# A change to a kernel

A Trainium2 kernel in raw Bass. Each change is traced through the code before it is run; then its result is given, and at the end why.

## The inputs

From the reference program:

~~~python
kernel_name = 'mk_recurrent_d2_jaxref_r8_3aef9d'
~~~

The reference program's inputs, by name, type and shape:

~~~text
L0_attn_hidden_states: float32 [8, 512, 128]
L0_attn_W_q: float32 [128, 128]
L0_attn_W_k: float32 [128, 128]
L0_attn_W_v: float32 [128, 128]
L0_attn_W_b: float32 [128, 4]
L0_attn_conv_w_q: float32 [128, 4]
L0_attn_conv_w_k: float32 [128, 4]
L0_attn_conv_w_v: float32 [128, 4]
L0_attn_fir_short_w: float32 [4, 32, 3]
L0_attn_fir_long_w: float32 [4, 32, 31]
L0_attn_W_fuse1: float32 [512, 256]
L0_attn_b_fuse1: float32 [256]
L0_attn_W_fuse2: float32 [256, 16]
L0_attn_b_fuse2: float32 [16]
L0_attn_others_log_tau: float32 [4]
L0_attn_norm_w: float32 [32]
L0_attn_W_o: float32 [128, 128]
L0_ffn_gate_w: float32 [128, 8]
L0_ffn_gate_b: float32 [8]
L0_ffn_w1: float32 [8, 128, 512]
L0_ffn_b1: float32 [8, 512]
L0_ffn_w2: float32 [8, 512, 128]
L0_ffn_b2: float32 [8, 128]
L0_ffn_ws1: float32 [128, 512]
L0_ffn_bs1: float32 [512]
L0_ffn_ws2: float32 [512, 128]
L0_ffn_bs2: float32 [128]
L1_attn_Wq: float32 [128, 128]
L1_attn_bq: float32 [128]
L1_attn_Wk: float32 [128, 128]
L1_attn_bk: float32 [128]
L1_ffn_bn_gamma: float32 [128]
L1_ffn_bn_beta: float32 [128]
L1_ffn_w_q: float32 [2048, 128]
L1_ffn_keys_p: float32 [8, 32, 2, 128]
L1_ffn_down: float32 [8192, 128]
L1_ffn_up: float32 [8192, 128]
~~~

## The kernel

This version passes the check below. Parts that the changes do not touch are left out, as marked.

~~~python
from contextlib import ExitStack
import numpy as np
import concourse.bass as bass
from concourse import mybir
F32 = mybir.dt.float32
U32 = mybir.dt.uint32
I32 = mybir.dt.int32
ALU = mybir.AluOpType
ACT = mybir.ActivationFunctionType
AX = mybir.AxisListType
NB, L, D = 8, 512, 128
TOK = NB * L
P = 128
TPB = L // P
NT = TOK // P
H, DK = 4, 32
C = 32
NCH = L // C
ITEMS = NB * NCH
PADV = 30
VW = PADV + L
E, HID = 8, 512
NX = E + 1
MB = HID // P
MT = 2
TT = MT * P
NTL = (2 * TOK + E * (TT - 1)) // TT
NTH = TOK // TT
# ... lines 29 to 34 stand in the diff
EB = NE // P
EPS = 1e-5
MIN_FLOOR, MAX_FLOOR = 0.01, 0.1
CREDIT = 2
def shape_constants():
# ... lines 40 to 42 left out
    parts = [
# ... lines 44 to 51 stand in the diff
        np.broadcast_to(np.tile(np.arange(NTH) * TT, E)[None, :], (P, E * NTH)),
        np.broadcast_to((np.arange(E)[None, :] < np.arange(E)[:, None]).reshape(1, E * E), (P, E * E)),
        np.broadcast_to(np.repeat(np.arange(NTL), E)[None, :], (P, NTL * E)),
# ... lines 55 to 61 stand in the diff
SMALLS, SMALL = {}, 0
for _n, _w in (("cw", 12), ("fs", 3), ("fl", 31), ("bf1", 2), ("nw", 1), ("b1", NX * MB), ("bq", 1), ("bk", 1),
# ... lines 64 to 66 left out
def gated_two_layer_kernel(nc, a, out):
    ctx = ExitStack()
    with ctx:
# ... lines 70 to 73 left out
        con = sb("con", [P, NCONST])
# ... lines 75 to 88 left out
        acc = sb("acc", [P, NT, D])
# ... lines 90 to 95 left out
        RA = sb("RA", [P, NT * D])
        RK = sb("RK", [P, ITEMS * 2 * C])
        RV = sb("RV", [P, NB * VW])
        RF = sb("RF", [P, 2 * TOK])
        RW = sb("RW", [P, 2 * NX * HID])
        RH = sb("RH", [P, 2 * MB * L])
        RP = sb("RP", [P, H * 16 * 16])
        RT = sb("RT", [P, 2 * L])
        RS = sb("RS", [P, 3 * NB * C])
        beta_it = sb("beta_it", [P, H, C])
        gl = sb("gl", [P, NT, E])
        banks = ctx.enter_context(nc.psum_tensor("bank", [P, 8 * 512], F32))
        pb = [banks[:, i * 512:(i + 1) * 512] for i in range(8)]
# ... lines 109 to 114 stand in the diff
        def col(name, n=None):
# ... lines 116 to 119 left out
        dT = RA[:, :].rearrange("p (b l) -> p b l", b=NB)
        kq = RK[:, :].rearrange("p (n s c) -> p n s c", s=2, c=C)
# ... lines 122 to 133 left out
        xg = RH[:, 2048:3072].rearrange("p (r q d) -> p r q d", r=EWN, q=MT)
        xgT = RH[:, 3072:3584].rearrange("p (r l) -> p r l", r=2)
        yE = RH[:, 3584:4096].rearrange("p (r q d) -> p r q d", r=2, q=MT)
        eb2 = eb2_t[:, :].rearrange("p (k d) -> p k d", k=EWN)
# ... lines 138 to 144 stand in the diff
        def S(name):
            if name not in s:
                s[name] = sem(name)
            return s[name]
        block = ctx.enter_context(nc.Block())
        x_d = a["x"].rearrange("(b q p) d -> b p q d", p=P, q=TPB)
        out_d = out.rearrange("(b q p) d -> b p q d", p=P, q=TPB)
# ... lines 152 to 158 stand in the diff
                b = pair * 2
# ... lines 160 to 183 left out
        kt = RT[:, :].rearrange("p (r n c) -> p r n c", r=2, n=NCH)
        cst = RA[:, 0:2 * NCH * 3 * C].rearrange("p (r n s c) -> p r n s c", r=2, n=NCH, s=3)
        blocks4 = blocks.rearrange("p (h c) -> p h c", h=H)
        vtok = vT[:, :, PADV:VW]
# ... lines 188 to 204 stand in the diff
        TH = TPB * H
        others = RH[:, 6 * L:6 * L + 3 * TH].rearrange("p (t h c) -> p t h c", h=H, c=3)
        osum, pval, pscale = (RH[:, 6 * L + k * TH:6 * L + (k + 1) * TH].rearrange("p (t h) -> p t h", h=H)
# ... lines 208 to 219 left out
        FIRS = [("s", 0), ("l", 0), ("s", 1), ("l", 1), ("s", 2)] + [("l", k) for k in range(2, 31)]
        FB = 13
# ... lines 222 to 230 stand in the diff
            body(NB, 0, False, True, True, False)
            body(NB + 1, 1, False, False, True, False)
        HP = 2
        diag = RA[:, :].rearrange("p (h x) -> p h x", h=H)[:, :, 0:C * C:C + 1]
        def substitute(eng, hs, done, prod_at, k0):
# ... lines 236 to 257 stand in the diff
            parts = len(loaded)
            for k in range(parts):
                dve.wait_ge(S(loaded[k]), 16)
                with dve.Fori(k * NB // parts, (k + 1) * NB // parts) as b:
# ... lines 262 to 676 left out
        def _(sp):
# ... lines 678 to 715 left out
            def tile_next(j):
                if j + EWN < NTL:
                    sp.wait_ge(S("ye_mm"), j + 1)
                    expert_of(j + EWN)
                    weights_in(j + EWN)
                if j + EWN < NTL:
                    sp.wait_ge(S("xt_mm"), j + 1)
                    sp.wait_ge(S(f"ld_xg{j % 2}"), 16 * ((j + 2) // 2 + 1))
                    rows_in(j + EWN)
                sp.wait_ge(S("ye_ready"), j + 1)
                sp.dma_start(ys_d[j * TT:(j + 1) * TT].rearrange("(q p) d -> p q d", p=P), yE[:, j % 2]).then_inc(S(f"ys_out{j % 2}"), 16)
            def chunk_out(b):
                r = b % 2
                sp.wait_ge(S("gram_v"), (b + 1) * TPB + TPB)
# ... lines 730 to 736 stand in the diff
                    sp.wait_ge(S("scattered"), 16 * 2 * NT)
                    for j in range(EWN):
# ... lines 739 to 742 left out
# ... lines 743 to 772 stand in the diff
                sp.dma_start(xr, x_d[bass.ds(b, 1)].squeeze(0)).then_inc(S("ld_xr"), 16)
            sync_layer1(sp)
        @block.gpsimd
        def _(pool):
# ... lines 777 to 779 left out
            pool.memset(RS[:, :], 0.0).then_inc(S("zeros"), 1)
# ... lines 781 to 789 left out
            for b in range(NB):
                for q in range(TPB):
                    pool.wait_ge(S("nrm_done"), b + 1 + CREDIT)
                    pool.wait_ge(S("gram_mm"), b * TPB + (q + 1))
                    pool.tensor_tensor(
                        KX[:, q % 2].rearrange("p n (h c) -> p n h c", h=H),
                        kq[:, b * NCH + q * 4:b * NCH + q * 4 + 4, 0, :].unsqueeze(2).to_broadcast([P, 4, H, C]),
                        blocks4.unsqueeze(1).to_broadcast([P, 4, H, C]), ALU.mult).then_inc(S("kx_ready"), 1)
# ... lines 798 to 817 stand in the diff
                    pool.wait_ge(S("mixed"), 4 * (n - 3))
# ... lines 819 to 826 stand in the diff
                    pool.wait_ge(S("ys_out0"), 16 * ((NTL + 1) // 2))
                    pool.wait_ge(S("ys_out1"), 16 * (NTL // 2))
# ... lines 829 to 836 stand in the diff
                pool.tensor_tensor(mC[:, 0], mC[:, 0], mC[:, 1], ALU.add).then_inc(S("fz_add"), 1)
# ... lines 838 to 851 stand in the diff
            pe.sem_inc(S("nrm_half"), 2 * CREDIT)
            pe.wait_ge(S("ld_const"), 80)
            for b0 in range(0, NB, 2):
                for r in range(2):
                    pe.wait_ge(S("xn_ready"), b0 + (r + 1))
                    pe.wait_ge(S("xT_ready"), b0 + (r + 1))
# ... lines 858 to 862 left out
            with pe.Fori(0, NB // 2) as pair:
                b0 = pair * 2
# ... lines 865 to 907 left out
            def body(b, r, conv_on, norm_on, products_on, experts_on):
# ... lines 909 to 940 left out
            pe.wait_ge(S("ha_ready"), NB * MB + 2)
            pe.wait_ge(S("ya_out"), NB + CREDIT)
            def rows_turn(j, bank):
# ... lines 944 to 951 stand in the diff
            def tile_hidden(j, b0):
                pe.wait_ge(S(f"ld_ew{j % EWN}"), 64 * (j // EWN + 1))
                pe.wait_ge(S("xt_ready"), j + 1)
                for m in range(MB):
                    if j >= 1:
                        ahead = 2 if j < NTB else 1
                        if j >= ahead:
                            pe.wait_ge(S("he_ready"), (j - ahead) * MB + 2 * (m // 2) + 2)
# ... lines 960 to 962 left out
            def tile_out(j, bank):
                pe.wait_ge(S("he_ready"), (j + 1) * MB)
                if j >= 1:
                    pe.wait_ge(S("ye_ready"), j)
                for q in range(MT):
                    y = bank[:, q * P:(q + 1) * P]
                    pe.matmul(y, ones[0:1, :], eb2[:, j % EWN, :], start=True, stop=False)
                    for m in range(MB):
                        mm = pe.matmul(y, hE[:, h_slot(j), m, q * P:(q + 1) * P], ew2[:, j % EWN, m, :],
                                       start=False, stop=(m == MB - 1))
                mm.then_inc(S("ye_mm"), 1)
            rows_turn(0, pb[6])
            for j in range(NTB):
                if j + 1 < NTB:
                    rows_turn(j + 1, pb[6])
                tile_hidden(j, 2 * (j % 2))
# ... lines 979 to 1026 stand in the diff
                    if k % 3 == 0:
                        rows_turn(j, pb[5])
# ... lines 1029 to 1048 stand in the diff
                    mm = pe.matmul(pb[m][:, :], wf1[:, k, m * P:(m + 1) * P], srcs[k], start=(k == 0), stop=(k == 3))
# ... lines 1050 to 1076 left out
            def body(b, r, gate, paths_on, out_on, _):
                if gate:
                    fuse_hidden(b, 0)
                if out_on:
                    mean_square(b - 2)
                if gate:
                    fuse_hidden(b, 1)
                if paths_on:
                    path_weights(b - 1, 1 - r)
                if gate:
# ... lines 1087 to 1093 stand in the diff
        def _(act):
            act.sem_inc(S("xT_ready"), CREDIT)
            act.sem_inc(S("beta_done"), CREDIT)
# ... lines 1097 to 1106 stand in the diff
            act.sem_inc(S("fz_rt"), 1)
# ... lines 1108 to 1110 left out
            with act.Fori(0, NB // 2) as pair:
                b0 = pair * 2
# ... lines 1113 to 1153 left out
            def nrm_root(b, r):
                act.wait_ge(S("nrm_done"), b + CREDIT)
                for k in range(2):
                    act.wait_ge(S("nrm_half"), 2 * b + (k + 1 + 2 * CREDIT))
                    op = act.activation(rn[:, k * L:(k + 1) * L], pb[(7, 2)[k]][:, :], ACT.Sqrt, bias=eps6)
                op.then_inc(S("nrm_rt"), 1)
            def kv_copy(b, r):
                act.wait_ge(S("k_turned"), b + 1)
                act.wait_ge(S("nrm_done"), b + 1 + CREDIT)
                act.sem_inc(S("mark"), 1)
# ... lines 1164 to 1174 stand in the diff
                if experts_on:
                    hidden(b)
                if isinstance(b, int) and b == 0:
                    act.wait_ge(S("topk"), 7)
                    act.activation(tw[:, 2, :], tw[:, 2, :], ACT.Exp).then_inc(S("top_e"), 1)
                if products_on:
                    kv_copy(b - 2, r)
                if norm_on:
                    nrm_root(b - 1, 1 - r)
                if experts_on:
                    shared_back(b, r)
# ... lines 1186 to 1192 stand in the diff
                if j >= 2:
# ... lines 1194 to 1200 stand in the diff
                for m in range(MB):
                    act.wait_ge(S("he_mm"), j * MB + 2 * (m // 2) + 2)
                    act.activation(hE[:, h_slot(j), m, :], pb[b0 + m // 2][:, (m % 2) * TT:(m % 2 + 1) * TT],
                                   ACT.Gelu, bias=eb1[:, j % EWN, m:m + 1]).then_inc(S("he_ready"), 1)
            def tile_back(j, bank):
                act.wait_ge(S("ye_mm"), j + 1)
                if j >= 2:
                    act.wait_ge(S(f"ys_out{j % 2}"), 16 * (j // 2))
                act.activation(yE[:, j % 2].rearrange("p q d -> p (q d)"), bank[:, 0:TT],
                               ACT.Copy).then_inc(S("ye_ready"), 1)
            act.wait_ge(S("ya_mm"), NB + 1)
            rows_back(0, pb[6])
            for j in range(NTB):
                if j + 1 < NTB:
                    rows_back(j + 1, pb[6])
                tile_hidden(j, 2 * (j % 2))
# ... lines 1217 to 1229 stand in the diff
                    if k % 3 == 0:
                        rows_back(j, pb[5])
# ... lines 1232 to 1257 stand in the diff
                if m == 0:
                    act.wait_ge(S("fl_mm"), b + 1)
                act.activation(hidT[:, r, m, :], pb[m][:, :], ACT.Gelu, bias=col("bf1", m)).then_inc(S("fh_ready"), 1)
            def exponentials(b):
                act.wait_ge(S("fg"), b * FG + 3)
                act.activation(others, others, ACT.Exp).then_inc(S("fg_e"), 1)
                act.activation(pval, lg[:, bass.ds(b * TPB, TPB), :, 3], ACT.Exp, scale=-1.0).then_inc(S("fg_e"), 1)
            def path_spread(b, r):
                act.wait_ge(S("pg_ready"), b + 1)
                act.wait_ge(S("fp_mm"), b + 1)
                act.activation(
                    Pst[:, r].rearrange("p q c (h d) -> p (q c h) d", h=H),
                    PG[:, bass.ds(b * TPB, TPB)].rearrange("p t c h -> p (t c h)").unsqueeze(2).to_broadcast([P, 64, DK]),
                    ACT.Copy).then_inc(S("fp_ready"), 1)
# ... lines 1272 to 1275 left out
            def root(b):
# ... lines 1277 to 1282 stand in the diff
                if out_on:
                    squares(b - 2, r)
                if gate:
                    fuse_gelu(b, r, 0)
                if out_on:
                    root(b - 2)
                if paths_on:
                    path_spread(b - 1, 1 - r)
# ... lines 1291 to 1299 stand in the diff
            dve.sem_inc(S("gl_done"), CREDIT)
            dve.sem_inc(S("conv_tap"), CONVC)
            dve.sem_inc(S("nrm_done"), CREDIT)
# ... lines 1303 to 1311 stand in the diff
# ... lines 1312 to 1315 left out
            dve.wait_ge(S("xn_turned"), CREDIT)
# ... lines 1317 to 1321 left out
            with dve.Fori(0, NB // 2) as pair:
                b0 = pair * 2
# ... lines 1324 to 1365 left out
            def taps(b, r):
                dve.wait_ge(S("conv_evac"), b + 1 + CREDIT)
                dve.wait_ge(S("silu_done"), b + 1)
                for k in range(4):
                    for c3 in range(3):
                        tap, src, dst = col("cw", c3 * 4 + k), pads[:, r, c3, k:k + L], cacc[:, r, c3, :]
# ... lines 1372 to 1377 left out
            def nrm_apply(b, r):
# ... lines 1379 to 1381 left out
# ... lines 1382 to 1391 stand in the diff
                    dve.wait_ge(S("gram_mm"), b * TPB + (q + 1 + CREDIT))
                    bank = pb[(3, 6, 5, 3)[q]][:, 0:8 * C].rearrange("p (n c) -> p n c", n=4)
                    dve.tensor_tensor(cst[:, r, q * 4:q * 4 + 4, 0:2, :].rearrange("p n s c -> p n (s c)"),
                                      bank[:, :, 0:2 * C], masks.unsqueeze(1).to_broadcast([P, 4, 2 * C]),
                                      ALU.mult).then_inc(S("gram_v"), 1)
            def route():
# ... lines 1398 to 1415 left out
                for k in range(5):
                    d = 1 << k
                    src, dst = run[1 - k % 2], run[k % 2]
# ... lines 1419 to 1452 left out
            def body(b, r, conv_on, norm_on, products_on, experts_on):
                if conv_on:
                    taps(b, r)
                if isinstance(b, int) and b == 0:
                    route()
                if products_on:
                    turn(b - 2, r)
                    mask_products(b - 2, r)
                if norm_on:
                    nrm_apply(b - 1, 1 - r)
# ... lines 1463 to 1473 left out
            def early_taps(b):
                at = {}
                for done in range(FA):
                    kind, k = FIRS[done]
                    final_tap = kind not in [x[0] for x in FIRS[done + 1:FA]]
                    part = pb[5 if kind == "s" else 7][:, :]
                    dst = (firs if kind == "s" else firl)[:, b, :] if final_tap else part
                    off = PADV - 2 + k if kind == "s" else k
                    src = vT[:, b, off:off + L]
# ... lines 1483 to 1490 left out
                    op.then_inc(S("fir"), 1)
# ... lines 1492 to 1496 left out
            substitute(dve, slice(HP, H), S("subst_v"), RT[:, 0:(H - HP) * 256], 0)
# ... lines 1498 to 1509 stand in the diff
                for j in range(first, first + count):
                    if j > 0:
                        dve.wait_ge(S("fir"), FA * NB + n * FB + j)
                    elif half:
                        dve.wait_ge(S("fir"), FA * NB + (n - NB + 1) * FB)
                    k = FIRS[FA + half * FB + j][1]
                    dve.scalar_tensor_tensor(dst, vT[:, b, k:k + L], col("fl", k), dst,
                                             ALU.mult, ALU.add).then_inc(S("fir"), 1)
            def mix(n):
                dve.wait_ge(S(f"y_back{n % 4}"), 64 * (n // 4 + 1))
                for k in range(2):
                    for q in range(2):
# ... lines 1522 to 1548 stand in the diff
                tiles = bass.ds(b * TPB, TPB)
                dve.wait_ge(S("fl_mm"), b + 1 + CREDIT)
# ... lines 1551 to 1608 left out
            def body(b, r, gate, paths_on, out_on, _):
                if paths_on:
                    gate_weights(b - 1)
                if out_on:
                    rms_norm(b - 2, r)
                if paths_on:
                    weigh(b - 1)
# ... lines 1616 to 1625 stand in the diff
# ... lines 1626 to 1654 left out
~~~

## The check

Each version is built for the chip and then run in the instruction-level simulator with its race detector on. The run must end, and the outputs must be finite and agree with the reference within bounds. A version can fail by a data race, a semaphore race, a deadlock, NaN or inf, wrong values, a read of memory that it has not written, or a refusal by the build. The simulator fills memory that was never written with NaN and refuses most reads of bytes that still belong to an earlier tile.

## Change 1, to the kernel above

~~~diff
--- before.py
+++ after.py
@@ -29,6 +29,7 @@
 EWN = 4
 SCAT0 = 24
 NTB = 23
+ONE_SLOT = NTB - 4
 ROUTED = 25
 PH, NK, PK = 8, 32, 8
 NE = NK * NK
@@ -44,8 +45,9 @@
         p == c,
         p // C == c // C,
         np.ones((P, P)),
-        -1.0 * (i > p % C),
+        -1.0 * (i < p % C),
         i >= p % C,
+        i == p % C,
         np.broadcast_to(np.arange(E)[None, :] - E, (P, E)),
         np.full((P, 1), 1e-6), np.full((P, 1), EPS),
         p < c,
@@ -55,7 +57,8 @@
     ]
     return np.ascontiguousarray(np.concatenate([np.asarray(x, np.float32) for x in parts], 1))
 O_ID, O_BLK, O_ONE, O_GRAM, O_LOC = 0, P, 2 * P, 3 * P, 3 * P + C
-O_IOTA = O_LOC + C
+O_EYE = O_LOC + C
+O_IOTA = O_EYE + C
 O_E6, O_E5, NCONST = O_IOTA + E, O_IOTA + E + 1, O_IOTA + E + 2
 O_THR, O_LESS, O_TILE = P, P + E * NTH, P + E * NTH + E * E
 NROUTE = O_TILE + NTL * E
@@ -109,6 +112,7 @@
         ident = con[:, O_ID:O_ID + P]
         blocks = con[:, O_BLK:O_BLK + P]
         ones = con[:, O_ONE:O_ONE + P]
+        eye = con[:, O_EYE:O_EYE + C]
         iota_e = con[:, O_IOTA:O_IOTA + E]
         eps6 = con[:, O_E6:O_E6 + 1]
         eps5 = con[:, O_E5:O_E5 + 1]
@@ -138,7 +142,7 @@
         beta_d = nc.dram_tensor("beta_d", (H, ITEMS, C), F32, kind="Internal").ap()
         gram_d = nc.dram_tensor("gram_d", (ITEMS, H, C, C), F32, kind="Internal").ap()
         inv_d = nc.dram_tensor("inv_d", (ITEMS, H, C, C), F32, kind="Internal").ap()
-        lv_d = nc.dram_tensor("lv_d", (P, ITEMS, 2, C), F32, kind="Internal").ap()
+        klv_d = nc.dram_tensor("klv_d", (P, ITEMS, 3, C), F32, kind="Internal").ap()
         xs_d = nc.dram_tensor("xs_d", (NTL * TT, D), F32, kind="Internal").ap()
         ys_d = nc.dram_tensor("ys_d", (NTL * TT, D), F32, kind="Internal").ap()
         s = {}
@@ -152,7 +156,7 @@
         def seq(b, n=L):
             return bass.ds(b * n, n)
         def h_slot(j):
-            return j % 2 if j < NTB else 0
+            return j % 2 if j < ONE_SLOT else 0
         def staggered(eng, lead, follow):
             lead(0, 0)
             with eng.Fori(0, (NB - 2) // 2) as pair:
@@ -188,17 +192,18 @@
         tw = scal[:, 0:4 * NT].rearrange("p (n t) -> p n t", n=4)
         itau = scal[:, 4 * NT:4 * NT + H]
         SW = NB * P
-        Wn = RW[:, 0:SW].rearrange("p (b c) -> p b c", b=NB)
-        Kb = RW[:, SW:3 * SW].rearrange("p (r b c) -> p r b c", r=2, b=NB)
-        Ub = RW[:, 3 * SW:4 * SW].rearrange("p (b c) -> p b c", b=NB)
-        yg = RW[:, 4 * SW:8 * SW].rearrange("p (s q k d) -> p s q k d", s=8, q=2, k=2)
+        Kb = RW[:, 0:2 * SW].rearrange("p (r b c) -> p r b c", r=2, b=NB)
+        Vb = RW[:, 2 * SW:4 * SW].rearrange("p (r b c) -> p r b c", r=2, b=NB)
+        yg = [RW[:, 4 * SW:8 * SW].rearrange("p (s q k d) -> p s q k d", s=8, q=2, k=2),
+              RK[:, 0:4 * SW].rearrange("p (s q k d) -> p s q k d", s=8, q=2, k=2)]
         Gb = [x.rearrange("p (b c) -> p b c", b=NB) for x in (RT[:, :], RW[:, 8 * SW:9 * SW])]
-        lv = RH[:, 1024:2048].rearrange("p (r b s c) -> p r b s c", r=2, b=NB, s=2)
+        kl = RH[:, 1024:2048].rearrange("p (r b x) -> p r b x", r=2, b=NB)
         Sb = RP[:, 0:SW].rearrange("p (b c) -> p b c", b=NB)
-        U4 = RS[:, 0:NB * C].rearrange("p (b c) -> p b c", b=NB)
-        S4 = RS[:, NB * C:2 * NB * C].rearrange("p (b c) -> p b c", b=NB)
+        Mb = RS[:, 0:2 * NB * C].rearrange("p (b x) -> p b x", b=NB)
+        St = RS[:, 2 * NB * C:].rearrange("p (b c) -> p b c", b=NB)
         kq5 = RK[:, :].rearrange("p (b n s c) -> p b n s c", b=NB, n=NCH, s=2)
-        zero = RS[:, 2 * NB * C:]
+        tr_ps, m_ps = (pb[k][:, :].rearrange("p (b x) -> p b x", b=NB) for k in (2, 3))
+        so_ps = [pb[k][:, :].rearrange("p (b x) -> p b x", b=NB) for k in (6, 4)]
         hidT = RH[:, 0:4 * L].rearrange("p (r m l) -> p r m l", r=2, m=2)
         lg = RH[:, 4 * L:5 * L].rearrange("p (t h c) -> p t h c", t=NT, h=H)
         PG = RH[:, 5 * L:6 * L].rearrange("p (t c h) -> p t c h", t=NT, c=4)
@@ -222,9 +227,16 @@
         FA = len(FIRS) - FB * NCH // NB
         EARLY = 3
         LATE = 13
-        def over_stages(eng, body):
+        TAIL = [[NTB + k // 3 for k in range(4 * n, 4 * n + 4) if k % 3 == 2 and NTB + k // 3 < NTL] for n in range(NCH)]
+        def over_stages(eng, body, flat=False):
             body(0, 0, True, False, False, True)
             body(1, 1, True, True, False, True)
+            if flat:
+                for b in range(2, NB):
+                    body(b, b % 2, True, True, True, True)
+                body(NB, 0, False, True, True, False)
+                body(NB + 1, 1, False, False, True, False)
+                return
             with eng.Fori(1, NB // 2) as pair:
                 for r in range(2):
                     body(pair * 2 + r, r, True, True, True, True)
@@ -236,22 +248,22 @@
             n_h = hs.stop - hs.start
             rows_of = att[:, hs]
             scale = beta_it[:, hs, :]
-            eng.tensor_tensor(rows_of, rows_of, scale.unsqueeze(2).to_broadcast([P, n_h, C, C]),
+            eng.tensor_tensor(rows_of, rows_of, scale.unsqueeze(3).to_broadcast([P, n_h, C, C]),
                               ALU.mult).then_inc(done, 1)
             for j in range(1, C - 1):
                 n = C - 1 - j
-                prod = prod_at[:, 0:n_h * j * n].rearrange("p (h k i) -> p h k i", h=n_h, k=j)
+                prod = prod_at[:, 0:n_h * j * n].rearrange("p (h i k) -> p h i k", h=n_h, k=j)
                 eng.wait_ge(done, k0 + 2 * j - 1)
-                eng.tensor_tensor(prod, rows_of[:, :, j, j + 1:C].unsqueeze(2).to_broadcast([P, n_h, j, n]),
-                                  rows_of[:, :, 0:j, j].unsqueeze(3).to_broadcast([P, n_h, j, n]),
+                eng.tensor_tensor(prod, rows_of[:, :, j + 1:C, j].unsqueeze(3).to_broadcast([P, n_h, n, j]),
+                                  rows_of[:, :, j, 0:j].unsqueeze(2).to_broadcast([P, n_h, n, j]),
                                   ALU.mult).then_inc(done, 1)
                 eng.wait_ge(done, k0 + 2 * j)
-                eng.tensor_tensor(rows_of[:, :, 0:j, j + 1:C], rows_of[:, :, 0:j, j + 1:C], prod,
+                eng.tensor_tensor(rows_of[:, :, j + 1:C, 0:j], rows_of[:, :, j + 1:C, 0:j], prod,
                                   ALU.add).then_inc(done, 1)
             eng.wait_ge(done, k0 + 2 * C - 3)
             eng.tensor_scalar(diag[:, hs], diag[:, hs], 1.0, None, ALU.add).then_inc(done, 1)
             eng.wait_ge(done, k0 + 2 * C - 2)
-            eng.tensor_tensor(rows_of, rows_of, scale.unsqueeze(3).to_broadcast([P, n_h, C, C]),
+            eng.tensor_tensor(rows_of, rows_of, scale.unsqueeze(2).to_broadcast([P, n_h, C, C]),
                               ALU.mult).then_inc(S("inv_ready"), 1)
         def moments(dve, x, sems, loaded):
             v, var, std, done = sems
@@ -730,7 +742,9 @@
                 sp.wait_ge(S("v_turned"), (b + 1) * TPB + TPB)
                 sp.dma_start(gram_d[b * NCH:(b + 1) * NCH].rearrange("n h j i -> (h j) n i"),
                              cst[:, r, :, 0, :]).then_inc(S(f"cst_out{r}"), 16)
-                sp.dma_start(lv_d[:, b * NCH:(b + 1) * NCH], cst[:, r, :, 1:3, :]).then_inc(S(f"cst_out{r}"), 16)
+                sp.dma_start(klv_d[:, b * NCH:(b + 1) * NCH, 1:3, :], cst[:, r, :, 1:3, :]).then_inc(S(f"cst_out{r}"), 16)
+                sp.wait_ge(S("k_turned"), b + 1 + CREDIT)
+                sp.dma_start(klv_d[:, b * NCH:(b + 1) * NCH, 0, :], kt[:, r]).then_inc(S(f"cst_out{r}"), 16)
             for b in range(NB):
                 if b == NB - 1:
                     sp.wait_ge(S("route"), ROUTED)
@@ -743,30 +757,41 @@
                         weights_in(j)
                 chunk_out(b)
             for r in range(2):
-                sp.wait_ge(S(f"cst_out{r}"), 16 * NB + 32)
-            sp.wait_ge(S("k_turned"), NB + CREDIT)
+                sp.wait_ge(S(f"cst_out{r}"), 24 * NB + 48)
             sp.dma_start(att[:, :, :, :], gram_d).then_inc(S("ld_att"), 16)
-            for j in range(NTB):
-                tile_next(j)
-            sp.wait_ge(S("inv_out"), 16)
-            sp.wait_ge(S("scan_zero"), 3)
-            inv_n = inv_d.rearrange("(b n) h j i -> n h j b i", b=NB)
-            lv_n = lv_d.rearrange("p (b n) s c -> p b n s c", b=NB)
-            def chunk_in(n, r):
-                sp.wait_ge(S("sc_u"), n + 1)
+            inv_n = inv_d.rearrange("(b n) h i j -> n h i b j", b=NB)
+            klv_n = klv_d.rearrange("p (b n) s c -> n p b s c", b=NB)
+            def keys_in(n, r):
+                sp.dma_start(kl[:, r].rearrange("p b (s c) -> p b s c", s=2), klv_n[n, :, :, 0:2]).then_inc(S(f"ld_lv{r}"), 16)
+            def values_in(n, r):
+                for h in range(H):
+                    sp.dma_start(Vb[h * C:(h + 1) * C, r, :, h * C:(h + 1) * C],
+                                 klv_n[n, h * C:(h + 1) * C, :, 2]).then_inc(S(f"ld_vs{r}"), 16)
+            def inverse_in(n, r):
                 for h in range(H):
                     sp.dma_start(Gb[r][h * C:(h + 1) * C, :, h * C:(h + 1) * C],
                                  inv_n[n, h]).then_inc(S(f"ld_g{r}"), 16)
-                sp.wait_ge(S("sc_o"), n + 1)
-                sp.dma_start(lv[:, r], lv_n[:, :, n]).then_inc(S(f"ld_lv{r}"), 16)
-            chunk_in(0, 0)
-            chunk_in(1, 1)
-            for n in range(NCH):
-                for k in range(4 * n, 4 * n + 4):
-                    if k % 4 == 3 and n + 2 < NCH:
-                        chunk_in(n + 2, n % 2)
-                    if k % 3 == 2 and NTB + k // 3 < NTL:
-                        tile_next(NTB + k // 3)
+            for j in range(NTB):
+                tile_next(j)
+                if j == 2:
+                    sp.wait_ge(S("scan_zero"), 3)
+                    values_in(0, 0)
+                    values_in(1, 1)
+                if j == ONE_SLOT - 1:
+                    keys_in(0, 0)
+                    keys_in(1, 1)
+            sp.wait_ge(S("inv_out"), 16)
+            for n in range(2, NCH + 1):
+                if n < NCH:
+                    sp.wait_ge(S("sc_m"), n - 1)
+                    inverse_in(n, n % 2)
+                    sp.wait_ge(S("sc_k"), n - 1)
+                    keys_in(n, n % 2)
+                if n >= 3:
+                    sp.wait_ge(S("sc_kv"), n - 2)
+                    values_in(n - 1, (n - 1) % 2)
+                for k in TAIL[n - 2]:
+                    tile_next(k)
             sp.wait_ge(S("sc_o"), NCH + CREDIT)
             with sp.Fori(0, NB) as b:
                 sp.wait_ge(S("x1_done"), b + 1)
@@ -798,20 +823,32 @@
                     n = SCAT0 + 2 * (b * TPB + q)
                     for m in range(n, min(n + 2, 2 * NT)):
                         scatter(m)
+            pool.wait_ge(S("nrm_done"), NB + CREDIT)
+            pool.wait_ge(S("nrm_half"), 2 * NB + 2 * CREDIT)
+            pool.memset(Vb[:, 0], 0.0).then_inc(S("scan_zero"), 1)
+            pool.memset(Vb[:, 1], 0.0).then_inc(S("scan_zero"), 1)
+            pool.memset(Gb[1], 0.0).then_inc(S("scan_zero"), 1)
             pool.wait_ge(S("ld_att"), 16)
             pool.wait_ge(S("beta_in"), 16)
             substitute(pool, slice(0, HP), S("subst"), RP[:, 0:HP * 256], 0)
             pool.wait_ge(S("inv_ready"), 2)
             pool.dma_start(inv_d, att[:, :, :, :]).then_inc(S("inv_out"), 16)
-            pool.wait_ge(S("gram_a"), NB + CREDIT)
             pool.memset(Gb[0], 0.0).then_inc(S("scan_zero"), 1)
-            pool.memset(Gb[1], 0.0).then_inc(S("scan_zero"), 1)
-            pool.memset(zero, 0.0).then_inc(S("scan_zero"), 1)
+            pool.wait_ge(S("scan_zero"), 4)
+            pool.wait_ge(S("inv_out"), 16)
+            inv_n = inv_d.rearrange("(b n) h i j -> n h i b j", b=NB)
+            for n in range(2):
+                for h in range(H):
+                    pool.dma_start(Gb[n][h * C:(h + 1) * C, :, h * C:(h + 1) * C],
+                                   inv_n[n, h]).then_inc(S("inv_out"), 16)
+                pool.wait_ge(S("inv_out"), 16 + 64 * (n + 1))
             def keys_spread(n):
-                pool.wait_ge(S("sc_s"), n + 1)
+                pool.wait_ge(S(f"ld_lv{n % 2}"), 16 * (n // 2 + 1))
+                if n >= 2:
+                    pool.wait_ge(S("sc_kv"), n - 1)
                 pool.tensor_tensor(
                     Kb[:, n % 2].rearrange("p b (h c) -> p b h c", h=H),
-                    kq5[:, :, n:n + 1, 0, :].to_broadcast([P, NB, H, C]),
+                    kl[:, n % 2, :, 0:C].unsqueeze(2).to_broadcast([P, NB, H, C]),
                     blocks4.unsqueeze(1).to_broadcast([P, NB, H, C]), ALU.mult).then_inc(S("sc_k"), 1)
             def gathers(n):
                 if n >= 4:
@@ -819,8 +856,9 @@
                 for q in range(2):
                     for k in range(2):
                         col_ = k * NT + 2 * n + q
-                        pool.indirect_dma_start(yg[:, n % 8, q, k, :], None, ys_d,
+                        pool.indirect_dma_start(yg[n // 8][:, n % 8, q, k, :], None, ys_d,
                                                 bass.IndirectOffsetOnAxis(ap=slot[:, col_:col_ + 1], axis=0)).then_inc(S(f"y_back{n % 4}"), 16)
+            pool.wait_ge(S("ya_mm"), NB + 1)
             for n in range(NCH):
                 keys_spread(n)
                 if n == LATE:
@@ -829,8 +867,9 @@
                 if n >= LATE:
                     gathers(2 * (n - LATE))
                     gathers(2 * (n - LATE) + 1)
-            for n in range(2 * (NCH - LATE), NCH):
+            for n in range(2 * (NCH - LATE), 8):
                 gathers(n)
+            pool.wait_ge(S("sc_o"), NCH + CREDIT)
             def fuse_sum(b, r):
                 pool.wait_ge(S("fz_mul"), 4 * (b + 1) + 1)
                 pool.wait_ge(S("fz_n"), b + 1)
@@ -838,14 +877,15 @@
                 pool.tensor_tensor(mC[:, 2], mC[:, 2], mC[:, 3], ALU.add).then_inc(S("fz_add"), 1)
                 pool.wait_ge(S("fz_add"), 3 * b + 2 + 3)
                 pool.tensor_tensor(oT[:, r], mC[:, 0], mC[:, 2], ALU.add).then_inc(S("fz_add"), 1)
-            with pool.Fori(0, NB // 2) as pair:
-                b0 = pair * 2
-                for r in range(2):
-                    fuse_sum(b0 + r, r)
+            for b in range(NB):
+                if b < 4:
+                    gathers(8 + 2 * b)
+                    gathers(9 + 2 * b)
+                fuse_sum(b, b % 2)
             pool_layer1(pool)
         @block.tensor
         def _(pe):
-            for n in ("xn_turned", "gate_mm", "gram_mm", "fl_mm", "fp_mm", "sc_u", "sc_s", "sc_o"):
+            for n in ("xn_turned", "gate_mm", "gram_mm", "fl_mm", "fp_mm", "sc_o"):
                 pe.sem_inc(S(n), CREDIT)
             for n in ("ya_mm", "fz_ms", "fz_wo"):
                 pe.sem_inc(S(n), 1)
@@ -944,8 +984,6 @@
                 pe.wait_ge(S(f"ld_xg{j % 2}"), 16 * (j // 2 + 1))
                 if j >= 1:
                     pe.wait_ge(S("xt_ready"), j)
-                    if j >= NTB:
-                        pe.wait_ge(S("ye_ready"), j)
                 for q in range(MT):
                     mm = pe.transpose(bank[:, q * P:(q + 1) * P], xg[:, j % EWN, q, :], ident)
                 mm.then_inc(S("xt_mm"), 1)
@@ -979,48 +1017,41 @@
                 if j > 0:
                     tile_out(j - 1, pb[4])
             tile_out(NTB - 1, pb[4])
-            pe.wait_ge(S("he_ready"), MB * NTB)
-            pe.wait_ge(S("xt_ready"), NTB)
-            pe.wait_ge(S("ye_ready"), NTB)
-            pe.wait_ge(S("scan_zero"), 3)
-            pe.wait_ge(S("fir"), FA * NB)
-            pe.matmul(pb[7][:, 0:NB * C], blocks, zero, start=True, stop=False, skip_group_check=True)
-            def step_w(n, r):
+            def step_m(n, r):
+                if n < 2:
+                    pe.wait_ge(S("inv_out"), 16 + 64 * (n + 1))
+                else:
+                    pe.wait_ge(S(f"ld_g{r}"), 64 * (n // 2))
+                pe.wait_ge(S(f"ld_lv{r}"), 16 * (n // 2 + 1))
+                if n > 0:
+                    pe.wait_ge(S("sc_mb"), n)
+                for b in range(NB):
+                    mm = pe.matmul(m_ps[:, b, :], Gb[r][:, b, :], kl[:, r, b, :], start=True, stop=True)
+                mm.then_inc(S("sc_m"), 1)
+            def step_kv(n, r):
+                pe.wait_ge(S("sc_mb"), n + 1)
                 pe.wait_ge(S("sc_k"), n + 1)
-                pe.wait_ge(S(f"ld_g{r}"), 64 * (n // 2 + 1))
-                pe.wait_ge(S("sc_wn"), n + 1)
+                if n > 0:
+                    pe.wait_ge(S("sc_tr"), n)
                 for b in range(NB):
-                    mm = pe.matmul(pb[2 + b // 4][:, (b % 4) * P:(b % 4 + 1) * P], Kb[:, r, b, :], Gb[r][:, b, :],
-                                   start=True, stop=True)
-                mm.then_inc(S("sc_w"), 1)
-            def step_u(n, r):
-                pe.wait_ge(S(f"ld_lv{r}"), 16 * (n // 2 + 1))
-                pe.wait_ge(S("sc_u4"), n + 1)
+                    mm = pe.matmul(tr_ps[:, b, :], Kb[:, r, b, :], Mb[:, b, :], start=True, stop=True)
+                mm.then_inc(S("sc_km"), 1)
+                pe.wait_ge(S(f"ld_vs{r}"), 64 * (n // 2 + 1))
+                if n >= 2:
+                    pe.wait_ge(S("sc_oe"), n - 1 + CREDIT)
+                    pe.wait_ge(S("sc_sb"), 2 * n - 1)
                 for b in range(NB):
-                    if b == 0:
-                        pe.wait_ge(S("sc_wn"), n + 2)
-                        pe.wait_ge(S("sc_s4"), n + 1)
-                    o = pb[6][:, b * C:(b + 1) * C]
-                    pe.matmul(o, Gb[r][:, b, :], lv[:, r, b, 1, :], start=True, stop=False)
-                    mm = pe.matmul(o, Wn[:, b, :], S4[:, b, :], start=False, stop=True)
-                mm.then_inc(S("sc_u"), 1)
-            def step_s(n, r):
-                pe.wait_ge(S("sc_u4"), n + 2)
+                    mm = pe.matmul(so_ps[r][:, b, :], Vb[:, r, b, :], Mb[:, b, :], start=(b == 0), stop=False,
+                                   skip_group_check=True)
+                mm.then_inc(S("sc_kv"), 1)
+            def step_so(n, r):
+                pe.wait_ge(S("sc_sb"), 2 * n + 1)
+                pe.wait_ge(S("sc_tr"), n + 1)
                 for b in range(NB):
-                    mm = pe.matmul(pb[7][:, b * C:(b + 1) * C], Kb[:, r, b, :], U4[:, b, :],
-                                   start=False, stop=False, skip_group_check=True)
-                mm.then_inc(S("sc_s"), 1)
-            def step_o(n, r):
-                pe.wait_ge(S("sc_ub"), n + 2)
-                pe.wait_ge(S("sc_sb"), n + 1)
-                pe.wait_ge(S("sc_oe"), n + CREDIT)
-                for b in range(NB):
-                    o = pb[4][:, b * C:(b + 1) * C]
-                    pe.matmul(o, Sb[:, b, :], kq5[:, b, n, 1, :],
-                              start=True, stop=False)
-                    mm = pe.matmul(o, Ub[:, b, :], lv[:, r, b, 0, :], start=False, stop=True)
+                    mm = pe.matmul(so_ps[r][:, b, :], Sb[:, b, :],
+                                   kq5[:, b, n].rearrange("p s c -> p (s c)"), start=False, stop=(b == NB - 1),
+                                   skip_group_check=True)
                 mm.then_inc(S("sc_o"), 1)
-            step_w(0, 0)
             def tile_part(k):
                 j = NTB + k // 3
                 if j < NTL:
@@ -1029,20 +1060,29 @@
                     elif k % 3 == 1:
                         tile_hidden(j, 0)
                     else:
-                        tile_out(j, pb[5])
+                        tile_out(j, pb[7])
+            pe.wait_ge(S("he_ready"), MB * NTB)
+            step_m(0, 0)
+            pe.wait_ge(S("xt_ready"), NTB)
+            step_kv(0, 0)
+            step_m(1, 1)
+            pe.wait_ge(S("ye_ready"), NTB)
+            pe.wait_ge(S("fir"), FA * NB)
             for n in range(NCH):
-                step_u(n, n % 2)
+                r = n % 2
+                step_so(n, r)
                 tile_part(4 * n)
                 if n + 1 < NCH:
-                    step_w(n + 1, 1 - n % 2)
+                    step_kv(n + 1, 1 - r)
                 tile_part(4 * n + 1)
-                step_s(n, n % 2)
+                if n + 2 < NCH:
+                    step_m(n + 2, r)
                 tile_part(4 * n + 2)
-                step_o(n, n % 2)
                 tile_part(4 * n + 3)
             pe.wait_ge(S("sc_oe"), NCH + CREDIT)
             def fuse_hidden(b, m):
                 pe.wait_ge(S("fh_ready"), 2 * b + (m + 1))
+                pe.wait_ge(S("fir"), b * FB + (FA * NB + 9 * FB))
                 srcs = [xT[:, seq(b)], firs[:, bass.ds(b, 1), :].squeeze(1), firl[:, bass.ds(b, 1), :].squeeze(1),
                         dT[:, bass.ds(b, 1), :].squeeze(1)]
                 for k in range(4):
@@ -1087,7 +1127,6 @@
                     fuse_logits(b, r)
                 if out_on:
                     project_out(b - 2)
-            pe.wait_ge(S("sc_s4"), NCH + 1)
             over_stages(pe, body)
             tensor_layer1(pe)
         @block.scalar
@@ -1097,10 +1136,7 @@
             act.sem_inc(S("conv_evac"), CREDIT)
             act.sem_inc(S("silu_done"), CREDIT)
             act.sem_inc(S("nrm_rt"), CREDIT)
-            act.sem_inc(S("gram_a"), CREDIT)
             act.sem_inc(S("ya_out"), CREDIT)
-            act.sem_inc(S("sc_wn"), 1)
-            act.sem_inc(S("sc_u4"), 1)
             act.sem_inc(S("sc_oe"), CREDIT)
             act.sem_inc(S("ha_ready"), 2)
             act.sem_inc(S("fh_ready"), CREDIT)
@@ -1164,11 +1200,11 @@
                 act.activation(kv_in[r][:, 0], kq[:, bass.ds(b * NCH, NCH), 0, :], ACT.Copy)
                 act.activation(kv_in[r][:, 1].rearrange("p n c -> p (n c)"), vtok[:, bass.ds(b, 1), :].squeeze(1),
                                ACT.Copy).then_inc(S("kv_in"), 1)
-            def keys_back(b, r):
+            def eye_in(b):
                 act.wait_ge(S("gram_mm"), (b + 1) * TPB + CREDIT)
-                act.wait_ge(S("k_turned"), b + 1 + CREDIT)
                 act.sem_inc(S("mark"), 1)
-                act.activation(kq[:, bass.ds(b * NCH, NCH), 0, :], kt[:, r], ACT.Copy).then_inc(S("gram_a"), 1)
+                act.activation(kq[:, bass.ds(b * NCH, NCH), 0, :], eye.unsqueeze(1).to_broadcast([P, NCH, C]),
+                               ACT.Copy).then_inc(S("eye_in"), 1)
             def body(b, r, conv_on, norm_on, products_on, experts_on):
                 if conv_on:
                     conv_in(b, r)
@@ -1186,7 +1222,7 @@
                 if conv_on:
                     conv_out(b, r)
                 if products_on:
-                    keys_back(b - 2, r)
+                    eye_in(b - 2)
             over_stages(act, body)
             def rows_back(j, bank):
                 act.wait_ge(S("xt_mm"), j + 1)
@@ -1194,7 +1230,7 @@
                     act.wait_ge(S("he_mm"), (j - 1) * MB)
                 act.activation(xgT[:, j % 2, :], bank[:, 0:TT], ACT.Copy).then_inc(S("xt_ready"), 1)
             def tile_hidden(j, b0):
-                if j >= NTB:
+                if j >= ONE_SLOT:
                     act.wait_ge(S("ye_mm"), j)
                 elif j >= 2:
                     act.wait_ge(S("ye_mm"), j - 1)
@@ -1217,13 +1253,6 @@
                 if j > 0:
                     tile_back(j - 1, pb[4])
             tile_back(NTB - 1, pb[4])
-            def weights_back(n):
-                act.wait_ge(S("sc_w"), n + 1)
-                act.wait_ge(S("sc_u"), n + CREDIT)
-                for k in range(2):
-                    op = act.activation(Wn[:, 4 * k:4 * k + 4, :].rearrange("p b c -> p (b c)"), pb[2 + k][:, :],
-                                        ACT.Copy, scale=-1.0)
-                op.then_inc(S("sc_wn"), 1)
             def tile_part(k):
                 j = NTB + k // 3
                 if j < NTL:
@@ -1232,26 +1261,24 @@
                     elif k % 3 == 1:
                         tile_hidden(j, 0)
                     else:
-                        tile_back(j, pb[5])
-            weights_back(0)
+                        tile_back(j, pb[7])
+            def m_back(n):
+                act.wait_ge(S("sc_m"), n + 1)
+                if n > 0:
+                    act.wait_ge(S("sc_kv"), n)
+                act.activation(Mb.rearrange("p b x -> p (b x)"), pb[3][:, :], ACT.Copy).then_inc(S("sc_mb"), 1)
+            m_back(0)
+            m_back(1)
             for n in range(NCH):
-                act.wait_ge(S("sc_u"), n + 1 + CREDIT)
-                act.wait_ge(S("sc_s"), n + CREDIT)
-                act.wait_ge(S("sc_ub"), n + 1)
-                act.activation(U4.rearrange("p b c -> p (b c)"), pb[6][:, 0:NB * C], ACT.Copy).then_inc(S("sc_u4"), 1)
+                act.wait_ge(S("sc_o"), n + 1 + CREDIT)
+                act.activation(dT[:, :, n * C:(n + 1) * C], so_ps[n % 2][:, :, C:2 * C],
+                               ACT.Copy).then_inc(S("sc_oe"), 1)
                 tile_part(4 * n)
-                if n + 1 < NCH:
-                    weights_back(n + 1)
                 tile_part(4 * n + 1)
-                act.wait_ge(S("sc_s"), n + 1 + CREDIT)
-                act.wait_ge(S("sc_sb"), n + 1)
-                act.activation(S4.rearrange("p b c -> p (b c)"), pb[7][:, 0:NB * C], ACT.Copy).then_inc(S("sc_s4"), 1)
+                if n + 2 < NCH:
+                    m_back(n + 2)
                 tile_part(4 * n + 2)
-                act.wait_ge(S("sc_o"), n + 1 + CREDIT)
-                act.activation(dT[:, :, n * C:(n + 1) * C], pb[4][:, 0:NB * C].rearrange("p (b c) -> p b c", b=NB),
-                               ACT.Copy).then_inc(S("sc_oe"), 1)
                 tile_part(4 * n + 3)
-            act.wait_ge(S("sc_sb"), NCH)
             act.activation(itau, rows[:, 16:20], ACT.Exp, scale=-1.0).then_inc(S("itau"), 1)
             def fuse_gelu(b, r, m):
                 act.wait_ge(S("fh_mm"), 2 * b + (m + 1))
@@ -1277,6 +1304,10 @@
                 act.wait_ge(S("fz_ms"), b + 2)
                 act.wait_ge(S("fz_n"), b + 2)
                 act.activation(rr, pb[7][:, :], ACT.Sqrt, scale=1.0 / DK, bias=eps5).then_inc(S("fz_rt"), 1)
+            def gate_half(k):
+                act.wait_ge(S("mixed"), (k + 1) * NT)
+                half = acc[:, k * (NT // 2):(k + 1) * (NT // 2), :]
+                act.activation(half, half, ACT.Silu).then_inc(S("g_ready"), 1)
             def body(b, r, gate, paths_on, out_on, _):
                 if paths_on:
                     exponentials(b - 1)
@@ -1291,9 +1322,10 @@
                 if gate:
                     fuse_gelu(b, r, 1)
                 if isinstance(b, int) and b == 1:
-                    act.wait_ge(S("mixed"), 2 * NT)
-                    act.activation(acc[:, :, :], acc[:, :, :], ACT.Silu).then_inc(S("g_ready"), 1)
-            over_stages(act, body)
+                    gate_half(0)
+                if isinstance(b, int) and b == 5:
+                    gate_half(1)
+            over_stages(act, body, flat=True)
             scalar_layer1(act)
         @block.vector
         def _(dve):
@@ -1303,9 +1335,8 @@
             dve.sem_inc(S("gram_v"), TPB)
             dve.sem_inc(S("v_turned"), TPB)
             dve.sem_inc(S("k_turned"), CREDIT)
-            dve.sem_inc(S("cst_out0"), 32)
-            dve.sem_inc(S("cst_out1"), 32)
-            dve.sem_inc(S("sc_ub"), 1)
+            dve.sem_inc(S("cst_out0"), 48)
+            dve.sem_inc(S("cst_out1"), 48)
             dve.sem_inc(S("fl_done"), 1)
             dve.sem_inc(S("fz_n"), CREDIT)
             dve.sem_inc(S("fz_add"), 3)
@@ -1382,10 +1413,9 @@
                 dve.tensor_tensor(RK[:, seq(b, 2 * L)], RK[:, seq(b, 2 * L)], rn,
                                   ALU.mult).then_inc(S("nrm_done"), 1)
             def turn(b, r):
-                dve.wait_ge(S(f"cst_out{r}"), 16 * b + (32 - 16 * r))
+                dve.wait_ge(S(f"cst_out{r}"), 24 * b + (48 - 24 * r))
                 dve.wait_ge(S("kv_in"), b + 1)
                 dve.transpose(cst[:, r, :, 2, :], kv_in[r][:, 1]).then_inc(S("v_turned"), TPB)
-                dve.wait_ge(S("gram_a"), b + 1)
                 dve.transpose(kt[:, r], kv_in[r][:, 0]).then_inc(S("k_turned"), 1)
             def mask_products(b, r):
                 for q in range(TPB):
@@ -1498,12 +1528,20 @@
             for b in range(EARLY, NB):
                 early_taps(b)
             dve.wait_ge(S("inv_ready"), 2)
-            dve.memset(S4, 0.0).then_inc(S("sc_s4"), 1)
             dve.memset(Sb, 0.0).then_inc(S("sc_sb"), 1)
-            def spread(dst, src):
-                return dve.tensor_tensor(dst.rearrange("p b (h c) -> p b h c", h=H),
-                                         src.unsqueeze(2).to_broadcast([P, NB, H, C]),
-                                         blocks4.unsqueeze(1).to_broadcast([P, NB, H, C]), ALU.mult)
+            dve.wait_ge(S("eye_in"), NB)
+            def state_back(n):
+                dve.wait_ge(S("sc_o"), n + 1 + CREDIT)
+                dve.transpose(St, so_ps[n % 2][:, :, 0:C]).then_inc(S("sc_sb"), 1)
+                dve.wait_ge(S("sc_sb"), 2 * n + 2)
+                dve.tensor_tensor(Sb.rearrange("p b (h c) -> p b h c", h=H),
+                                  St.unsqueeze(2).to_broadcast([P, NB, H, C]),
+                                  blocks4.unsqueeze(1).to_broadcast([P, NB, H, C]), ALU.mult).then_inc(S("sc_sb"), 1)
+            def step_back(n):
+                dve.wait_ge(S("sc_km"), n + 1)
+                dve.tensor_tensor(kq5[:, :, n].rearrange("p b s c -> p b (s c)"),
+                                  kq5[:, :, n].rearrange("p b s c -> p b (s c)"), tr_ps,
+                                  ALU.subtract).then_inc(S("sc_tr"), 1)
             def add_taps(n, first, count):
                 b, half = n % NB, n // NB
                 dst = firl[:, b, :]
@@ -1522,27 +1560,25 @@
                         t = 2 * n + q
                         if k == 1:
                             dve.wait_ge(S("mixed"), 4 * n + q + 1)
-                        dve.scalar_tensor_tensor(acc[:, t, :], yg[:, n % 8, q, k, :], tw[:, k, t:t + 1], acc[:, t, :],
+                        dve.scalar_tensor_tensor(acc[:, t, :], yg[n // 8][:, n % 8, q, k, :], tw[:, k, t:t + 1], acc[:, t, :],
                                                  ALU.mult, ALU.add).then_inc(S("mixed"), 1)
-            def step(n):
-                if n > 0:
-                    dve.wait_ge(S("sc_s4"), n + 1)
-                    dve.wait_ge(S("sc_o"), n + CREDIT)
-                    spread(Sb, S4).then_inc(S("sc_sb"), 1)
-                add_taps(n, 0, 4)
-                dve.wait_ge(S("sc_u4"), n + 2)
-                spread(Ub, U4).then_inc(S("sc_ub"), 1)
-                add_taps(n, 4, FB - 4)
+            step_back(0)
             dve.wait_ge(S("fir"), FA * NB)
             dve.wait_ge(S("topk"), 14)
             dve.wait_ge(S("ya_out"), NB + CREDIT)
             for n in range(NCH):
-                step(n)
-                if n >= LATE:
-                    for k in range(4 * (n - LATE), 4 * (n - LATE) + 4):
-                        mix(k)
-            for k in range(4 * (NCH - LATE), NCH):
+                if n + 1 < NCH:
+                    state_back(n)
+                add_taps(n, 0, 4)
+                if n + 1 < NCH:
+                    step_back(n + 1)
+                add_taps(n, 4, FB - 4)
+                if n > LATE:
+                    mix(2 * (n - LATE) - 2)
+                    mix(2 * (n - LATE) - 1)
+            for k in range(2 * (NCH - LATE) - 2, 8):
                 mix(k)
+            dve.wait_ge(S("mixed"), 32)
             paths = [firs, firl, dT, vtok]
             b3 = [P, TPB, H, 3]
             def gate_logits(b):
@@ -1616,10 +1652,13 @@
                 if gate:
                     gate_logits(b)
                 if out_on:
-                    dve.wait_ge(S("g_ready"), 1)
+                    dve.wait_ge(S("g_ready"), 1 if b < 6 else 2)
                     gated_residual(b - 2)
+                if 2 <= b < 6:
+                    mix(4 + 2 * b)
+                    mix(5 + 2 * b)
             dve.wait_ge(S("itau"), 1)
-            over_stages(dve, body)
+            over_stages(dve, body, flat=True)
             vector_layer1(dve)
 def kernel(**inputs):
     import concourse.bacc as bacc
~~~

### Trace

1. Hunks in order.
 - Constants: `ONE_SLOT` = 19, gram mask flipped, `eye` columns added.
 - DRAM: `lv_d` becomes three-slot `klv_d`.
 - Aliases: new `Kb`, `Vb`, two-part `yg`, `kl`, `Mb`, `St`, banks 2, 3, 6, 4.
 - `TAIL` and `flat` stages; `substitute` transposed.
 - SP: three writes per chunk, `keys_in`, `values_in`, `inverse_in`.
 - Pool: early memsets, own Gb loads, `keys_spread` from `kl`, gathers split.
 - PE: `step_m`, `step_kv`, `step_so`; tail output in bank 7.
 - ACT: `eye_in`, `m_back`, `gate_half`.
 - DVE: `state_back`, `step_back`, mixes moved.

2. Constants. `eye` sits after `i >= p % C`, and `O_EYE = O_LOC + C` followed by `O_IOTA = O_EYE + C` matches that position. NCONST follows from `O_IOTA`. `con` grows by 128 bytes per partition.

3. Algebra of the inverse. The mask `-1.0 * (i < p % C)` keeps row > column. The first scaling with `unsqueeze(3)` multiplies each row by its beta. The update is rows[i,k] += rows[i,j]·rows[j,k], with shapes [P,h,n,j] on both sides. At j=1 n=30, at j=15 n=16 (240 of 256 words per head), and at j=30 n=1. The last scaling multiplies columns. The result is T·diag(beta), called Tb.

4. Algebra of the scan. Gb holds Tb with its row on the partition, so `step_m` gives M = Tbᵀ[K | Lᵀ]. `tr_ps` is KᵀM. `step_back` makes [I | Qᵀ] − KᵀM, and `eye_in` supplied I. Vb against Mb gives [(KᵀTbV)ᵀ | (L Tb V)ᵀ], and Sb adds the state part. Columns 0:C are the new state transposed and columns C:2C are the output. `dve.transpose(St, ...)` turns the 32×32 blocks, and the spread rebuilds the block diagonal. This is the same delta rule.

5. `cst_out`. It starts at 48, and each chunk adds 48. `turn(b)` waits 24b+48−24r: b=0 48, b=1 48, b=2 96, b=7 192. Four chunks per parity reach 240 = `24 * NB + 48`. The wait also covers the DMA that reads `kt`, which replaces `gram_a`. SP issues that DMA after `k_turned` reaches b+3, which is turn b with the credit.

6. Is `kq` overwritten with the identity too soon? `eye_in(b)` waits `gram_mm` (b+1)*4+2, so all four products are done, and with them the Pool's KX reads. ACT's own `kv_copy` read is covered by the same wait: DVE's `turn(b)` waits `kv_in`, and PE's product q=3 waits a `gram_v` that DVE raises after it. `dve.wait_ge(S("eye_in"), NB)` guards the first subtraction.

7. hE slot 1 against `kl` = RH[1024:2048]. Tile 17 is the last user of slot 1. `keys_in` is issued after `tile_next(18)`, which waited `ye_ready` 19. Could tile 19 deadlock on one slot? ACT waits `ye_mm` 19, which is tile_out(18). That needs `he_ready` 76 and `ye_ready` 18, both already produced. PE's `tile_hidden(19)` waits, besides its own weights and `xt_ready`, only on tile 17. Progress holds.

8. Loads. Pool zeroes both halves of Vb and Gb[1], and SP waits `scan_zero` 3 before values. Pool waits 4 and `inv_out` 16 before its Gb loads; PE waits 80 and 144. For n=2, PE waits `ld_g0` 64. SP reloads Gb after `sc_m` n−1, `kl` also after `sc_k` n−1, and Vb after `sc_kv` n−2. For n=9, 15 each names the previous user of that parity; for n=2 the Gb and `kl` waits do. No two loads on one semaphore overlap unobserved.

9. Early memsets over RW. They wait `nrm_done` and `nrm_half` totals, while Kb additionally waits `ya_mm`. The former tenants of RW[2048:4096] and RW[8192:9216] are in left-out lines 160 to 183 and 122 to 133, so no fault can be shown there. The homes of `mC` and `Pst` against the RK half of `yg` are also left out.

10. PSUM in the scan. Bank 6 is first written by `step_kv(0)` after `xt_ready` 23, and bank 4 by `step_kv(1)` after `ye_ready` 23. Banks 2 and 3 follow `he_ready` 92. The start flag on b=0 clears the bank's bits; the others overwrite, then `step_so` adds. The PSUM page says exactly this for bits on trn2. Later reuse waits `sc_oe` n−1+2 and `sc_sb` 2n−1. For n=2 that is 3 and 3, the evacuation and state 0. Bank 2 waits `sc_tr` n, bank 3 `sc_mb` n. Bank 7 and bank 5 wait `fir` FA*NB.

11. Two readers of one bank. `state_back(n)` and ACT's dT copy both wait only `sc_o` n+3, and both read bank 6 or 4 in disjoint columns. Nothing orders them. The Trainium skill's "PSUM — Partial Sum Buffer" counts read against read on one bank and quadrant as a collision on silicon. The listed check is a simulator's race detector; whether it counts two reads is not shown. No bytes are written by either, so values stay right in a byte-wise model. The risk remains open.

12. `sc_sb` counts. Memset 1; state_back(n) gives 2n+2 and 2n+3. `step_so(n)` waits 2n+1: n=0 1, n=7 15, n=15 31. Mb is rewritten only after `sc_kv` n.

13. Tail deadlock. At SP n=2, `TAIL[0]` asks for tile 23, whose output follows `step_m(2)` and waits on nothing unissued. At n=13, `TAIL[11]` asks for tile 38; `step_m(13)` and `step_kv(12)` have their loads. `TAIL[12..15]` name tiles past 38 and are empty. Pool's stop at LATE comes after `keys_spread(13)`, which suffices until those tiles leave.

14. Gathers and mixes. gathers(4) waits `mixed` 4, which is mix(0) in DVE n=14. Its `step_back(15)` needs `keys_spread(15)`, placed before gathers(4). gathers(8) onwards write RK after `sc_o` 18, past every `kq5` read. gathers(12) waits 36, mix(8) in body 2; gathers(14) waits 44, mix(10) in body 3. fuse_sum(3) then feeds body 5. `gate_half(0)` needs 32 and covers tiles 0–15; `gate_half(1)` needs 64, from body 5. Residual(4) in body 6 waits `g_ready` 2. PE's `fir` wait at b=7 is FA*NB+16*FB, the total.

15. Operands. The subtraction has one PSUM input, the transpose reads fp32 PSUM into SBUF, and Pool touches SBUF only. All are legal by the access tables.

16. Weighing. Counts, algebra and progress agree. The riskiest new access is the pair of reads in banks 6 and 4, unordered with each other but closed against the next write by `pe.wait_ge(S("sc_oe"), n - 1 + CREDIT)` and the `sc_sb` wait. Next is RW tenancy in unseen lines. The forecast is a pass, with a bank conflict or race as the main alternative.

Verdict before the run: it passes the check (chance of passing: 72 in 100).

### Result

The version failed with a data race.

~~~text
PsumBankConflict: PSUM bank conflict (core 0): Activation READ(bank) and the earlier DVE READ(bank) both use PSUM bank 6, partitions 0-31, and nothing orders them: the earlier instruction is DVE instruction #410 and engine Activation is only synchronized with DVE instructions through #409.
Prior Instruction I-10872 : DVE StreamTranspose wait:S[sc_o]>=3 out=[dt.float32@RS_set+512:[[768, 128], [1, 256]]] in=[dt.float32@bank_set+3072:[[4096, 128], [64, 8], [1, 32]]]  update:S[sc_sb]++1
Current Instruction I-8257 : ACT Activation wait:S[sc_o]>=3 out=[dt.float32@RA_set:[[4096, 128], [512, 8], [1, 32]]] in=[dt.float32@bank_set+3104:[[4096, 128], [64, 8], [1, 32]], 0, 1, 0] func=ActivationFunctionType.Copy  update:S[sc_oe]++1
~~~

## Trying a fix

Step 11 found this fault. In the message both `sc_o>=3` waits are n=0; DVE #410 transposes bank 6 from 3072 while ACT copies from 3104, having seen only #409. ACT must wait for that transpose, `sc_sb` 2n+2; n=15 has none. The other scan banks have one evacuating engine.

~~~diff
--- before.py
+++ after.py
@@ -1272,4 +1272,6 @@
             for n in range(NCH):
                 act.wait_ge(S("sc_o"), n + 1 + CREDIT)
+                if n + 1 < NCH:
+                    act.wait_ge(S("sc_sb"), 2 * n + 2)
                 act.activation(dT[:, :, n * C:(n + 1) * C], so_ps[n % 2][:, :, C:2 * C],
                                ACT.Copy).then_inc(S("sc_oe"), 1)
~~~

The memset gives `sc_sb` 1 and transpose n raises it to 2n+2, so ACT's copy follows the DVE read. The spread's increment follows the counted one. `state_back(n)` needs only `sc_o` and earlier steps, whose `m_back` calls precede the copy, so no cycle appears; at n=14 it precedes the first mix. The left risk is a second fault hidden until now, chiefly the tenancy of RW and RK or the late gathers. Chance of passing: 77 in 100.

The patched version passed the check.

The run confirms that the added wait orders the pair; the patched version was not run on a chip. The patch cures the fault, giving up the overlap of the two reads in trips 0 to 14. "The other scan banks have one evacuating engine" is false of bank 4, which both engines read on odd trips, under the same wait. "ACT must wait" is too strong: DVE could wait on `sc_oe` instead.

## Why change 1 failed

The rule comes from the PSUM page and the message: two engines on one bank × quadrant must be ordered, even read against read.

The old scan had no such pair. State was in `pb[7]`, output in `pb[4]`, ACT read both, and DVE took its inputs from the SBUF copies `S4` and `U4`.

A chip would be harmed if the reads overlap, which is likely since one increment releases both (not run). The page measured ScalarE-read with VectorE-read raising `PSUM_COLLISION` and mostly returning wrong data.

The trace in hindsight. The forecast before the first run was wrong. Step 11 reached the exact pair and even cited the read-against-read rule, but left it with "whether it counts two reads is not shown" and "No bytes are written by either, so values stay right in a byte-wise model". The result shows that the check does count two reads, and the PSUM page gives bank × quadrant as the unit, disjoint columns included. The page also says colliding readers mostly get wrong data, so the comfort about values does not carry over to a chip.

Step 16 then called the pair "closed against the next write". The two waits it names, on `sc_oe` and `sc_sb` in PE, protect a later matmul from each reader; they put no order between the readers.

A recount of the counts in steps 5, 12, 13 and 14 finds them right: `cst_out` 240, `sc_sb` 2n+2 and 2n+3, tile 38 as the last tile, and `mixed` 36 and 44. Step 9 left the tenancy of RW and RK open; the patched version passed with those lines as they were.

To carry over. When a change packs two results into one PSUM bank and gives them to ScalarE and VectorE, check that, where both touch the same quadrant, one read is ordered after the other, for example by a wait on the other reader's semaphore; a shared wait on the matmul and disjoint columns do not order them.
